# A change to a kernel

A Trainium2 kernel in Tile for eight cores. Each change is traced through the code before it is run; then its result is given, and at the end why.

## The inputs

From the reference program:

~~~python
kernel_name = 'mk_adj_ffn_d1_adj_r2_994187'
~~~

The reference program's inputs, by name, type and shape, before any split over the cores:

~~~text
x: bfloat16 [8192, 128]
adj: bfloat16 [8192, 8192]
L0_gnn_W: bfloat16 [128, 128]
L0_ffn_ln1_w: bfloat16 [128]
L0_ffn_ln2_w: bfloat16 [128]
L0_ffn_wq: bfloat16 [128, 128]
L0_ffn_wk: bfloat16 [64, 128]
L0_ffn_wv: bfloat16 [64, 128]
L0_ffn_wo: bfloat16 [128, 128]
L0_ffn_router_w: bfloat16 [8, 128]
L0_ffn_w1: bfloat16 [8, 341, 128]
L0_ffn_w2: bfloat16 [8, 128, 341]
L0_ffn_w3: bfloat16 [8, 341, 128]
~~~

## The kernel

This version passes the check below.

~~~python
from contextlib import ExitStack
import ml_dtypes
import numpy as np
import concourse.bass as bass
from concourse import mybir
F32 = mybir.dt.float32
F16 = mybir.dt.float16
BF16 = mybir.dt.bfloat16
F8 = mybir.dt.float8e4
ACTF = mybir.ActivationFunctionType
ALU = mybir.AluOpType
AXX = mybir.AxisListType.X
NT, NC, NB = 8192, 8, 8
HID, NE = 341, 8
HF = HID * NE
NK = 22
PAIRS = [(t, e) for e in range(NE) for t in range(NK) if max(128 * t, HID * e) < min(128 * t + 128, HID * e + HID)]
NP = len(PAIRS)
SPLIT = [t for t in range(NK) if 128 * t // HID != min(128 * t + 127, HF - 1) // HID]
assert NP == NK + len(SPLIT)
WHERE = {(t, e): NK + SPLIT.index(t) if t in SPLIT and e > 128 * t // HID else t for t, e in PAIRS}
N_AT = 16
def input_shard_spec():
    return {}
def _tables():
    inv = 1.0 / 10000.0 ** (np.arange(0, 32, 2, dtype=np.float32) / 32)
    fr = np.outer(np.arange(NT, dtype=np.float32), inv)
    emb = np.concatenate([fr, fr], axis=-1).astype(np.float32)
    rope = np.zeros((NC, 128, NB, 2, 128), np.float32)
    for c in range(NC):
        for j, f in enumerate((np.cos, np.sin)):
            rope[c, :, :, j] = np.tile(f(emb[c::8]).T, (4, 1)).reshape(128, NB, 128)
    mask = np.zeros((NC, 128, 2, 2, 2, 32), np.float32)
    k = np.arange(128)
    key = 8 * (k % 16) + k // 16
    for c in range(NC):
        m = (key[:, None] <= 8 * np.arange(16)[None] + c).astype(np.float32)
        mask[c, :, :, 0, :, :16] = m[:, None, None]
        mask[c, :, :, 0, :, 16:] = 1.0
        mask[c, :, :, 1, :, 16:] = m[:, None, None]
    r, cc = np.arange(128)[:, None], np.arange(NC)[:, None, None]
    t, k = np.divmod(np.arange(1024), 128)
    ktok = 8 * (16 * t + k % 16) + k // 16
    neg = np.where(ktok[None, None] <= 8 * r[None] + cc, 0.0, -1e30).astype(ml_dtypes.bfloat16)
    cst = np.zeros((128, NP + 2), np.float32)
    for n, (t, e) in enumerate(PAIRS):
        h = 128 * t + np.arange(128)
        cst[:, n] = (h >= HID * e) & (h < HID * e + HID)
    dup = (np.arange(128) // 32) % 2
    cst[:, NP] = dup
    cst[:, NP + 1] = 1.0 - 2.0 * dup
    return rope.reshape(NC, 128, NB * 256), mask.reshape(NC, 128, 256).astype(ml_dtypes.bfloat16), cst, neg
def _gnn_order():
    t_in = [4.3 + 1.59 * (n + 1) for n in range(4 * NB)]
    s_ok = [1e9] * NB
    free, slot, ready, left = list(range(N_AT)), {}, {}, {}
    todo = [(i, b) for i in range(NB) for b in range(NB)]
    order, t, n = [], 4.3, 0
    while n < 4 * NB or todo:
        if n < 4 * NB and t_in[n] <= t and free:
            i, q = divmod(n, 4)
            slot[i, q] = free.pop(0)
            t += 1.1
            ready[i, q] = t + 1.4
            left[i, q] = 2
            if q == 3:
                s_ok[i] = t + (7.0 if i < NB - 1 else 4.0)
            order.append(("T", i, q))
            n += 1
            continue
        for i, b in todo:
            if ready.get((i, b // 2), 1e9) <= t and s_ok[b] <= t:
                todo.remove((i, b))
                t += 0.55
                order.append(("P", i, b))
                left[i, b // 2] -= 1
                if not left[i, b // 2]:
                    free.append(slot[i, b // 2])
                break
        else:
            t += 0.05
    return order, slot
def kernel(tc, ins, outs):
    nc = tc.nc
    out = outs[0]
    rope_np, mask_np, cst_np, neg_np = _tables()
    rope_d = nc.inline_tensor(rope_np, name="rope_tab")
    mask_d = nc.inline_tensor(mask_np, name="mask_tab")
    cst_d = nc.inline_tensor(cst_np, name="cst_tab")
    neg_d = nc.inline_tensor(neg_np, name="neg_tab")
    id_d = nc.inline_tensor(np.eye(128, dtype=np.float32), name="eye_tab")
    pid = nc.sync.partition_id()
    x_src = ins["x"][:, :].rearrange("(a p c) d -> c p a d", c=NC, p=128)[bass.ds(pid, 1)].rearrange("o p a d -> (o p) a d")
    a_src = ins["adj"][:, :].rearrange("(a p c) j -> c a p j", c=NC, p=128)[bass.ds(pid, 1)]
    rope_src = rope_d[:, :, :][bass.ds(pid, 1)].rearrange("o p (a f) -> (o p) a f", a=NB)
    out_v = out[:, :].rearrange("(a p c) d -> a p c d", p=128, c=NC)
    es = ExitStack()
    with es:
        sb = es.enter_context(tc.sbuf_pool(name="sb", bufs=1))
        wk = wk0 = es.enter_context(tc.sbuf_pool(name="wk", bufs=2))
        ps = es.enter_context(tc.psum_pool(name="ps", bufs=1))
        def ps_s(shape, dt=F32, name="s"):
            return ps.tile(shape, dt, name=name, tag="s", bufs=2)
        def ps_m(shape, dt=F32, name="m"):
            return ps.tile(shape, dt, name=name, tag="m", bufs=1)
        x_bf = sb.tile([128, NB, 128], BF16, name="x_bf")
        nc.sync.dma_start(out=x_bf[:], in_=x_src)
        idf = sb.tile([128, 128], F32, name="idf")
        nc.scalar.dma_start(out=idf[:], in_=id_d[:, :])
        wg_n = sb.tile([128, 128], BF16, name="wg_n")
        nc.scalar.dma_start(out=wg_n[:], in_=ins["L0_gnn_W"][:, :])
        cst = sb.tile([128, NP + 2], F32, name="cst")
        nc.scalar.dma_start(out=cst[:], in_=cst_d[:, :])
        wq_n = sb.tile([128, 128], BF16, name="wq_n")
        nc.scalar.dma_start(out=wq_n[:], in_=ins["L0_ffn_wq"][:, :])
        wkv_n = sb.tile([128, 128], BF16, name="wkv_n")
        nc.scalar.dma_start(out=wkv_n[0:64, :], in_=ins["L0_ffn_wk"][:, :])
        nc.scalar.dma_start(out=wkv_n[64:128, :], in_=ins["L0_ffn_wv"][:, :])
        wo_n = sb.tile([128, 128], BF16, name="wo_n")
        nc.scalar.dma_start(out=wo_n[:], in_=ins["L0_ffn_wo"][:, :])
        rw_n = sb.tile([8, 128], BF16, name="rw_n")
        nc.scalar.dma_start(out=rw_n[:], in_=ins["L0_ffn_router_w"][:, :])
        ln_n = sb.tile([128, 2], BF16, name="ln_n")
        nc.scalar.dma_start(out=ln_n[:, 0:1], in_=ins["L0_ffn_ln1_w"].rearrange("(c o) -> c o", o=1))
        nc.scalar.dma_start(out=ln_n[:, 1:2], in_=ins["L0_ffn_ln2_w"].rearrange("(c o) -> c o", o=1))
        mask = sb.tile([128, 8, 32], BF16, name="mask")
        idb = sb.tile([128, 128], BF16, name="idb")
        nc.vector.tensor_copy(idb[:], idf[:])
        idh = sb.tile([128, 128], F16, name="idh")
        nc.vector.tensor_copy(idh[:], idf[:])
        mhalf = sb.tile([128, 8], F32, name="mhalf")
        nc.gpsimd.memset(mhalf[:], -0.5)
        late = {"e": sb.tile([128, 9], F32, name="ebase")}
        nc.gpsimd.memset(late["e"][:, 0:8], float(np.e))
        nc.gpsimd.memset(late["e"][:, 8:9], -1.0)
        def powm(o, i, n):
            nc.gpsimd.tensor_tensor(o, i, mhalf[:, :n], ALU.pow)
        S_all = [sb.tile([128, NC, 128], F16, name=f"S{a}") for a in range(NB)]
        S_own = [sb.tile([128, 128], F16, name=f"So{a}") for a in range(NB)]
        KV = [sb.tile([128, NC, 192], F16, name=f"KV{a}") for a in range(NB)]
        KV_own = [sb.tile([128, 192], F16, name=f"KVo{a}") for a in range(NB)]
        Kp = [sb.tile([128, 8, 128], F16, name=f"Kp{a}") for a in range(NB)]
        QT = sb.tile([128, NB, 2, 128], F16, name="QT")
        V = [sb.tile([128, 8, 2, 33], F16, name=f"V{a}") for a in range(NB)]
        for a in range(NB):
            nc.gpsimd.memset(V[a][:, :, :, 32:33], 1.0)
        dinv = sb.tile([128, NB], F32, name="dinv")
        x1 = [sb.tile([128, 128], F32, name=f"x1_{a}") for a in range(NB)]
        mvx = sb.tile([128, NB, 2], F32, name="mvx")
        rrx = sb.tile([128, NB, 2], F32, name="rrx")
        R_all = [t[:].bitcast(BF16) for t in S_all]
        yall = sb.tile([128, NB, 4, 32], F16, name="yall")
        lsave = sb.tile([128, NB, 5], F32, name="lsave")
        fine = sb.tile([128, 1], F32, name="fine")
        onef = sb.tile([128, 128], F32, name="onef")
        nc.gpsimd.memset(onef[:], 1.0)
        flag_own = sb.tile([128, 4], F32, name="flag_own")
        flag_all = sb.tile([128, NC, 4], F32, name="flag_all")
        diagP = []
        for t in range(4):
            P = sb.tile([128, 2, 2, 2, 128], BF16, name=f"dP{t}")
            if t:
                nc.gpsimd.memset(P[:].rearrange("p g s h q -> p (g s h) q")[:, :, 0 : 32 * t], 0.0)
            diagP.append(P)
        shared = [t[:] for t in S_all + KV] + [flag_all[:]]
        cc = es.enter_context(tc.collective(replica_groups=[list(range(NC))], shared_outs=shared, sems=4 * NB + 1))
        def allgather(dst, src, slot):
            inc = cc.remote_dma_broadcast_einops(dst, src, remote_sem=cc.sems[slot], repeat="R p f -> S p R f")
            cc.wait_inc(cc.sems[slot], inc, acquire=[dst])
        acc = [ps.tile([128, 4, 128], F32, name=f"acc{i}", tag=f"acc{i}", bufs=1) for i in range(2)]
        acc_started = [False, False]
        def acc_mm(i, lhsT, rhs):
            t = acc[i % 2]
            nc.tensor.matmul(t[:, i // 2, :], lhsT, rhs, start=not acc_started[i % 2], stop=True, skip_group_check=True)
            acc_started[i % 2] = True
        gnn = ExitStack()
        anp = gnn.enter_context(tc.sbuf_pool(name="anp", bufs=3))
        atp = gnn.enter_context(tc.sbuf_pool(name="atp", bufs=1))
        s32 = atp.tile([128, NB, 128], F32, name="s32")
        AT_slots = [atp.tile([128, 2, NC, 128], BF16, name=f"at{i}") for i in range(N_AT)]
        order, slot = _gnn_order()
        WgT = sb.tile([128, 128], BF16, name="WgT")
        pw = ps_m([128, 128], BF16)
        nc.tensor.transpose(pw[:], wg_n[:], idb[:])
        nc.vector.tensor_copy(WgT[:], pw[:])
        mv0 = sb.tile([128, NB, 2], F32, name="mv0")
        for a in range(NB):
            st = wk.tile([128, 6], F32, name="st")
            nc.vector.bn_stats(st[:], x_bf[:, a, :])
            nc.vector.bn_aggr(mv0[:, a, :], st[:])
        ve0 = sb.tile([128, NB], F32, name="ve0")
        nc.vector.tensor_scalar(ve0[:], mv0[:, :, 1], 1e-5, None, ALU.add)
        r0 = sb.tile([128, NB], F32, name="r0")
        powm(r0[:], ve0[:], NB)
        def support(a):
            ln = wk.tile([128, 128], F16, name="ln")
            nc.vector.tensor_scalar(ln[:], x_bf[:, a, :], mv0[:, a, 0:1], r0[:, a : a + 1], ALU.subtract, ALU.mult)
            yield "m"
            pt = ps_m([128, 128], F16)
            nc.tensor.transpose(pt[:], ln[:], idh[:])
            lnT = wk.tile([128, 128], F16, name="lnT")
            nc.vector.tensor_copy(lnT[:], pt[:])
            yield "m"
            pp = ps_m([128, 128])
            nc.tensor.matmul(pp[:], lnT[:], WgT[:], start=True, stop=True)
            nc.vector.tensor_copy(s32[:, a, :], pp[:])
        rs = {}
        def transposes(a, q):
            if q == 0:
                rs[a] = wk.tile([128, 4], F32, name="rs")
            An = anp.tile([128, 2048], BF16, name="An")
            nc.sync.dma_start(out=An[:], in_=a_src[:, a].rearrange("o p j -> (o p) j")[:, q * 2048 : q * 2048 + 2048])
            if q < 3:
                junk = wk.tile([128, 2048], BF16, name="junk", bufs=1)
                nc.scalar.activation(junk[:], An[:], ACTF.Copy, accum_out=rs[a][:, q : q + 1])
            else:
                junk = wk.tile([128, 1024], BF16, name="junk8", bufs=1)
                nc.vector.scalar_tensor_tensor(junk[:], An[:, 0:1024], 1.0, An[:, 1024:2048], ALU.mult, ALU.add, accum_out=rs[a][:, q : q + 1])
            pt = ps_s([128, 2, NC, 128], BF16)
            Av = An[:].rearrange("p (b l c) -> p b c l", b=2, c=NC)
            for b2 in range(2):
                for c in range(NC):
                    nc.tensor.transpose(pt[:, b2, c, :], Av[:, b2, c, :], idb[:])
            at = AT_slots[slot[a, q]]
            nc.vector.tensor_copy(at[:].rearrange("p b c i -> p (b c i)"), pt[:].rearrange("p b c i -> p (b c i)"))
        def degrees(a):
            r3 = wk.tile([128, 1], F32, name="r3")
            nc.vector.tensor_reduce(r3[:], rs[a][:], AXX, ALU.add)
            deg = wk.tile([128, 1], F32, name="deg")
            nc.vector.tensor_scalar(deg[:], r3[:], 1.0, None, ALU.add)
            powm(dinv[:, a : a + 1], deg[:], 1)
        def send_support(a):
            nc.vector.tensor_scalar(S_own[a][:], s32[:, a, :], dinv[:, a : a + 1], None, ALU.mult)
            allgather(S_all[a][:], S_own[a][:], a)
        def product(i, b):
            if b == i:
                acc_mm(i, idh[:], S_own[i][:])
            at = AT_slots[slot[i, b // 2]]
            for c in range(NC):
                acc_mm(i, at[:, b % 2, c, :], S_all[b][:, c, :])
        lnw = sb.tile([128, 2], F32, name="lnw")
        Wn = sb.tile([128, 3, 128], BF16, name="Wn")
        Wr = sb.tile([128, 3, 128], BF16, name="Wr")
        WvT = sb.tile([128, 64], BF16, name="WvT")
        WoT = sb.tile([128, 128], BF16, name="WoT")
        RwT = sb.tile([128, 8], F32, name="RwT")
        def att_weights():
            nc.sync.dma_start(out=mask[:], in_=mask_d[:, :, :][bass.ds(pid, 1)].rearrange("o p l -> (o p) l"))
            nc.vector.tensor_copy(lnw[:], ln_n[:])
            def rot_weights(m, src):
                for u in range(2):
                    wn = Wn[:, m, :].rearrange("c (g u f d) -> c g u f d", g=2, u=2, f=2)[:, :, u]
                    wr = Wr[:, m, :].rearrange("c (g u f d) -> c g u f d", g=2, u=2, f=2)[:, :, u]
                    nc.vector.tensor_copy(wn, src)
                    nc.vector.tensor_scalar(wr[:, :, 0, :], src[:, :, 1, :], -1.0, None, ALU.mult)
                    nc.vector.tensor_copy(wr[:, :, 1, :], src[:, :, 0, :])
            yield "m"
            pt = ps_m([128, 128], BF16)
            nc.tensor.transpose(pt[:], wq_n[:], idb[:])
            qn = wk.tile([128, 128], BF16, name="qn", bufs=1)
            nc.vector.tensor_copy(qn[:], pt[:])
            yield "x"
            qv = qn[:].rearrange("c (g h f d) -> c h g f d", g=2, h=2, f=2)
            for h2 in range(2):
                rot_weights(h2, qv[:, h2])
                yield "m"
            pt = ps_m([128, 128], BF16)
            nc.tensor.transpose(pt[:], wkv_n[:], idb[:])
            qn = wk.tile([128, 128], BF16, name="qn", bufs=1)
            nc.vector.tensor_copy(qn[:], pt[:])
            yield "x"
            rot_weights(2, qn[:, 0:64].rearrange("c (g f d) -> c g f d", g=2, f=2))
            nc.vector.tensor_copy(WvT[:], qn[:, 64:128])
            yield "m"
            pt = ps_m([128, 128], BF16)
            nc.tensor.transpose(pt[:], wo_n[:], idb[:])
            nc.vector.tensor_copy(WoT[:], pt[:])
            yield "m"
            pt = ps_m([128, 8], BF16)
            nc.tensor.transpose(pt[:], rw_n[:], idb[0:8, 0:8])
            nc.vector.tensor_copy(RwT[:], pt[:])
        spare = {"n": 0, "tags": ["m"]}
        def bank(shape, dt=F32):
            spare["n"] += 1
            tag = spare["tags"][spare["n"] % len(spare["tags"])]
            return ps.tile(shape, dt, name="bk", tag=tag, bufs=1)
        def head(a):
            t1 = wk.tile([128, 128], F32, name="t1", bufs=1)
            nc.scalar.activation(t1[:], acc[a % 2][:, a // 2, :], ACTF.Relu, scale=dinv[:, a : a + 1])
            nc.vector.tensor_tensor(x1[a][:], t1[:], x_bf[:, a, :], ALU.add)
            st = wk.tile([128, 6], F32, name="st")
            nc.vector.bn_stats(st[:], x1[a][:])
            nc.vector.bn_aggr(mvx[:, a, :], st[:])
            v2 = wk.tile([128, 2], F32, name="v2")
            nc.gpsimd.tensor_scalar(v2[:, 0:1], mvx[:, a, 1:2], 1.0 + 1e-6, 1e-11, ALU.mult, ALU.add)
            nc.gpsimd.tensor_scalar(v2[:, 1:2], mvx[:, a, 1:2], 1e-5, None, ALU.add)
            powm(rrx[:, a, :], v2[:], 2)
        def tail(a):
            first = a == 0
            early = "twk" not in late
            wk = wk0 if early else late["twk"]
            rp = wk.tile([128, 2, 128], F32, name="rp", bufs=2 if early else 3)
            nc.sync.dma_start(out=rp[:].rearrange("p t l -> p (t l)"), in_=rope_src[:, a])
            hn = wk.tile([128, 128], F32, name="hn", bufs=2 if early else 3)
            spread = nc.vector if a < 2 else nc.gpsimd
            spread.tensor_scalar(hn[:], x1[a][:], mvx[:, a, 0:1], rrx[:, a, 0:1], ALU.subtract, ALU.mult)
            if a >= 2:
                yield "w"
            yield "m"
            pt = bank([128, 128])
            nc.tensor.transpose(pt[:], hn[:], idf[:])
            hT = wk.tile([128, 2, 128], BF16, name="hT", bufs=2 if early else 3)
            nc.scalar.activation(hT[:, 0, :], pt[:], ACTF.Copy, scale=lnw[:, 0:1])
            nc.vector.scalar_tensor_tensor(hT[:, 1, :], pt[:], lnw[:, 0:1], hT[:, 0, :], ALU.mult, ALU.subtract)
            yield "m"
            pn = ps_s([128, 512])[:] if first else bank([128, 512])[:]
            pn = pn[:, 0:384].rearrange("p (m l) -> p m l", m=3)
            for m in (2, 0, 1):
                for u in range(2):
                    nc.tensor.matmul(pn[:, m, :], Wn[:, m, :], hT[:, u, :], start=(u == 0), stop=(u == 1))
            ta = wk.tile([128, 3, 128], F32, name="ta", bufs=2 if early else 3)
            cosb = rp[:, 0:1, :]
            if first:
                nc.vector.tensor_tensor(ta[:, 2, :], pn[:, 2, :], rp[:, 0, :], ALU.mult)
            else:
                nc.vector.tensor_tensor(ta[:], pn, cosb.to_broadcast([128, 3, 128]), ALU.mult)
            if not first:
                yield "m"
            pr = ps_s([128, 512])[:] if first else bank([128, 512])[:]
            prv = pr[:, 0:384].rearrange("p (m l) -> p m l", m=3)
            for m in (2, 0, 1):
                for u in range(2):
                    nc.tensor.matmul(prv[:, m, :], Wr[:, m, :], hT[:, u, :], start=(u == 0), stop=(u == 1))
            for hf in range(2):
                for u in range(2):
                    nc.tensor.matmul(pr[64 * hf : 64 * hf + 64, 384:448], WvT[:], hT[:, u, 64 * hf : 64 * hf + 64], start=(u == 0), stop=(u == 1))
            tb = wk.tile([128, 3, 128], F32, name="tb", bufs=2 if early else 3)
            nc.vector.tensor_tensor(tb[:, 2, :], prv[:, 2, :], rp[:, 1, :], ALU.mult)
            ks = wk.tile([128, 128], F32, name="ks", bufs=2 if early else 3)
            nc.vector.tensor_tensor(ks[:], ta[:, 2, :], tb[:, 2, :], ALU.add)
            (nc.scalar.copy if first else nc.vector.tensor_copy)(KV_own[a][:, 128:192], pr[:, 384:448])
            k16 = wk.tile([128, 128], F16, name="k16", bufs=2 if early else 3)
            spread.tensor_scalar(k16[:], ks[:], cst[:, NP + 1 : NP + 2], None, ALU.mult)
            if a < 2:
                nc.vector.scalar_tensor_tensor(KV_own[a][:, 0:128], ks[:], cst[:, NP : NP + 1], k16[:], ALU.mult, ALU.add)
            else:
                nc.gpsimd.tensor_scalar(ks[:], ks[:], cst[:, NP : NP + 1], None, ALU.mult)
                nc.gpsimd.tensor_tensor(KV_own[a][:, 0:128], ks[:], k16[:], ALU.add)
            allgather(KV[a][:], KV_own[a][:], NB + a)
            if first:
                nc.vector.tensor_tensor(ta[:, 0:2, :], pn[:, 0:2, :], cosb.to_broadcast([128, 2, 128]), ALU.mult)
            nc.vector.tensor_tensor(tb[:, 0:2, :], prv[:, 0:2, :], rp[:, 1:2, :].to_broadcast([128, 2, 128]), ALU.mult)
            spread.tensor_tensor(QT[:, a], ta[:, 0:2, :], tb[:, 0:2, :], ALU.add)
            for _ in range((1, 3)[a] if a < 2 else 6):
                yield "w"
            yield "x"
            nc.vector.tensor_copy(Kp[a][:].rearrange("p s (c r) -> p s c r", c=NC), KV[a][:, :, 0:128].rearrange("p c (s r) -> p s c r", r=16))
            vt = wk.tile([128, 4, 128], F16, name="vt", bufs=2 if early else 3)
            nc.vector.tensor_copy(vt[:].rearrange("p s (c r) -> p s c r", c=NC), KV[a][:, :, 128:192].rearrange("p c (s r) -> p s c r", r=16))
            vts[a] = vt
        vts = {}
        def vtail(a):
            vt = vts[a]
            yield "m"
            pv = bank([128, 4, 128], F16)
            for t in range(4):
                nc.tensor.transpose(pv[:, t, :], vt[:, t, :], idh[:])
            for h in range(2):
                (nc.scalar.copy if a < 3 else nc.vector.tensor_copy)(V[a][:, 4 * h : 4 * h + 4, :, 0:32], pv[:, :, 64 * h : 64 * h + 64].rearrange("p t (g d) -> p t g d", g=2))
        def open_pools():
            late["moe"] = es.enter_context(tc.sbuf_pool(name="moe", bufs=1, reuse_waits="tile"))
            late["twk"] = es.enter_context(tc.sbuf_pool(name="twk", bufs=1, reuse_waits="tile"))
            late["mwk"] = es.enter_context(tc.sbuf_pool(name="mwk", bufs=2, reuse_waits="tile"))
        def moe_weights():
            moe, mwk = late["moe"], late["mwk"]
            wn = []
            for n in ("L0_ffn_w1", "L0_ffn_w3"):
                w = moe.tile([128, NK, 128], BF16, name=n[-2:] + "n")
                nc.vector.memset(w[32:64, NK - 1, :], 0.0)
                nc.vector.memset(w[64:128, NK - 1, :], 0.0)
                src = ins[n][:, :, :].rearrange("e h c -> (e h) c")
                nc.sync.dma_start(out=w[:, 0 : NK - 1, :], in_=src[0 : 128 * (NK - 1)].rearrange("(t p) c -> p t c", p=128))
                nc.sync.dma_start(out=w[0 : HF - 128 * (NK - 1), NK - 1, :], in_=src[128 * (NK - 1) :])
                wn.append(w)
            w2n = moe.tile([128, NK * 128], BF16, name="w2n")
            nc.vector.memset(w2n[:, HF:], 0.0)
            nc.sync.dma_start(out=w2n[:, 0:HF].rearrange("c (e h) -> c e h", e=NE), in_=ins["L0_ffn_w2"][:, :, :].rearrange("e c h -> c e h"))
            late["W1T"] = W1T = moe.tile([128, NK, 128], BF16, name="W1T")
            late["W3T"] = W3T = moe.tile([128, NK, 128], BF16, name="W3T")
            late["W2T"] = W2T = moe.tile([128, NP, 128], BF16, name="W2T")
            late["R_own"] = [moe.tile([128, 128], BF16, name=f"Ro{a}") for a in range(NB)]
            for _ in range(6):
                yield "w"
            yield "m"
            for w, WT in zip(wn, (W1T, W3T)):
                for t0 in range(0, NK, 4):
                    n = min(4, NK - t0)
                    pt = bank([128, 4, 128], BF16)
                    for t in range(n):
                        nc.tensor.transpose(pt[:, t, :], w[:, t0 + t, :], idb[:])
                    nc.vector.tensor_copy(WT[:, t0 : t0 + n, :], pt[:, 0:n, :])
                    yield "m"
            for t0 in range(0, NK, 4):
                n = min(4, NK - t0)
                pt = bank([128, 4, 128], BF16)
                for j in range(n):
                    nc.tensor.transpose(pt[:, j, :], w2n[:, 128 * (t0 + j) : 128 * (t0 + j) + 128], idb[:])
                nc.vector.tensor_copy(W2T[:, t0 : t0 + n, :], pt[:, 0:n, :])
                for t in range(t0, t0 + n):
                    if t in SPLIT:
                        j = NK + SPLIT.index(t)
                        k = PAIRS.index((t, 128 * t // HID))
                        nc.gpsimd.tensor_scalar(W2T[:, j, :], W2T[:, t, :], cst[:, k + 1 : k + 2], None, ALU.mult)
                        nc.gpsimd.tensor_scalar(W2T[:, t, :], W2T[:, t, :], cst[:, k : k + 1], None, ALU.mult)
                yield "m"
        fronts = {}
        def front(a):
            mwk, yb = late["mwk"], ybs[a]
            pt = ps_m([128, 128], F16)
            nc.tensor.transpose(pt[:], yb.rearrange("p h d -> p (h d)"), idh[:])
            yT = mwk.tile([128, 128], F16, name="yT")
            nc.vector.tensor_copy(yT[:], pt[:])
            yr = mwk.tile([128, 128], F32, name="yr")
            nc.vector.tensor_scalar(yr[:], x1[a][:], mvx[:, a, 0:1], rrx[:, a, 1:2], ALU.subtract, ALU.mult)
            yield "w"
            yield "m"
            po = ps_m([128, 128])
            nc.tensor.matmul(po[:], yT[:], WoT[:], start=True, stop=True)
            xa = mwk.tile([128, 128], F32, name="xa")
            nc.vector.tensor_tensor(xa[:], po[:], yr[:], ALU.add)
            sq = mwk.tile([128, 128], F32, name="sq")
            ss = lsave[:, a, 4:5]
            nc.vector.scalar_tensor_tensor(sq[:], xa[:], 1.0, xa[:], ALU.mult, ALU.mult, accum_out=ss)
            ms = mwk.tile([128, 1], F32, name="ms")
            nc.vector.tensor_scalar(ms[:], ss, 1.0 / 128, 1e-6, ALU.mult, ALU.add)
            rf = mwk.tile([128, 1], F32, name="rf")
            powm(rf[:], ms[:], 1)
            yield "w"
            yield "w"
            yield "x"
            base = mwk.tile([128, 128], F32, name="base")
            nc.gpsimd.tensor_tensor(base[:], xa[:], x1[a][:], ALU.add)
            fl = mwk.tile([128, 128], F32, name="fl")
            nc.vector.tensor_scalar(fl[:], xa[:], rf[:], None, ALU.mult)
            yield "w"
            yield "m"
            pf = ps_m([128, 128])
            nc.tensor.transpose(pf[:], fl[:], idf[:])
            fT = mwk.tile([128, 128], F32, name="fT")
            nc.vector.tensor_scalar(fT[:], pf[:], lnw[:, 1:2], None, ALU.mult)
            fTb = mwk.tile([128, 128], F16, name="fTb")
            nc.gpsimd.tensor_copy(fTb[:], fT[:])
            yield "w"
            yield "m"
            pr = ps_m([128, 8])
            nc.tensor.matmul(pr[:], fT[:], RwT[:], start=True, stop=True)
            lg = mwk.tile([128, 8], F32, name="lg")
            nc.vector.tensor_copy(lg[:], pr[:])
            m8 = mwk.tile([128, 8], F32, name="m8")
            nc.vector.max(m8[:], lg[:])
            nm = mwk.tile([128, 1], F32, name="nm")
            nc.vector.tensor_scalar(nm[:], m8[:, 0:1], -1.0, None, ALU.mult)
            yield "w"
            yield "x"
            ex = mwk.tile([128, 8], F32, name="ex")
            Z = mwk.tile([128, 1], F32, name="Z")
            nc.scalar.activation(ex[:], lg[:], ACTF.Exp, bias=nm[:], accum_out=Z[:])
            yield "x"
            em = mwk.tile([128, 8], F32, name="em")
            s2_ = mwk.tile([128, 1], F32, name="s2_")
            nc.vector.scalar_tensor_tensor(em[:], lg[:], m8[:, 1:2], ex[:], ALU.is_ge, ALU.mult, accum_out=s2_[:])
            den = mwk.tile([128, 1], F32, name="den")
            nc.gpsimd.tensor_scalar(den[:], Z[:], 1e-9, s2_[:], ALU.mult, ALU.add)
            gt = mwk.tile([128, 8], F32, name="gt")
            rd = mwk.tile([128, 1], F32, name="rd")
            nc.gpsimd.tensor_tensor(rd[:], den[:], late["e"][:, 8:9], ALU.pow)
            nc.gpsimd.tensor_scalar(gt[:], em[:], rd[:], 0.5, ALU.mult, ALU.mult)
            fronts[a] = fTb, gt, base
        hhs, groups = {}, {}
        def up(a):
            mwk, W1T, W3T = (late[n] for n in ("mwk", "W1T", "W3T"))
            fTb = fronts[a][0]
            hhs[a] = hh = [mwk.tile([128, 2, 128], BF16, name="hh", bufs=NK) for _ in range(NK // 2)]
            groups[a] = 0
            for n in range(NK // 2):
                h = ps.tile([128, 4, 128], F32, name="h13", tag=f"acc{(a + n) % 2}", bufs=1)
                for j in range(2):
                    nc.tensor.matmul(h[:, j, :], W1T[:, 2 * n + j, :], fTb[:], start=True, stop=True)
                for j in range(2):
                    nc.tensor.matmul(h[:, 2 + j, :], W3T[:, 2 * n + j, :], fTb[:], start=True, stop=True)
                yield "A"
                th = mwk.tile([128, 2, 128], F32, name="th")
                nc.scalar.activation(th[:], h[:, 0:2], ACTF.Tanh, scale=0.5)
                qq = mwk.tile([128, 2, 128], F32, name="qq")
                nc.vector.scalar_tensor_tensor(qq[:], th[:], 1.0, h[:, 0:2], ALU.add, ALU.mult)
                yield "A2"
                nc.vector.tensor_tensor(hh[n][:], qq[:], h[:, 2:4], ALU.mult)
                groups[a] = n + 1
                if n < NK // 2 - 1:
                    yield "B"
        def need(e):
            return min(HID * e + HID - 1, HF - 1) // 256 + 1
        def down(a, send=None):
            mwk, W2T, R_own = (late[n] for n in ("mwk", "W2T", "R_own"))
            fTb, gt, prev = fronts[a]
            for e in range(NE):
                pm = ps_m([128, 128], name="pm")
                mine = [k for k in range(NP) if PAIRS[k][1] == e]
                for k in mine:
                    t = PAIRS[k][0]
                    nc.tensor.matmul(pm[:], hhs[a][t // 2][:, t % 2, :], W2T[:, WHERE[PAIRS[k]], :], start=(k == mine[0]), stop=(k == mine[-1]))
                yield "G"
                nxt = R_own[a] if e == NE - 1 else mwk.tile([128, 128], F32, name="mo")
                nc.vector.scalar_tensor_tensor(nxt[:], pm[:], gt[:, e : e + 1], prev[:], ALU.mult, ALU.add)
                prev = nxt
                if e < NE - 1:
                    yield e + 1
            dst, slot = send(a) if send else (R_all[a], 2 * NB + a)
            allgather(dst, R_own[a][:], slot)
            nc.sync.dma_start(out=out_v[a], in_=dst)
        def last_tile(a, fill, rest, check):
            mwk, W1T, W3T, W2T, R_own = (late[n] for n in ("mwk", "W1T", "W3T", "W2T", "R_own"))
            yb = ybs[a]
            wm = ps_s([128, 2, 512])
            def warm(n):
                for _ in range(n):
                    nc.tensor.matmul(wm[:, 0, 0:128], idb[:], idb[:], start=True, stop=True)
            warm(10)
            pt = ps_m([128, 128], F16)
            nc.tensor.transpose(pt[:], yb.rearrange("p h d -> p (h d)"), idh[:])
            rest[0]()
            warm(7)
            yT = mwk.tile([128, 128], F16, name="yT")
            nc.vector.tensor_copy(yT[:], pt[:])
            po = ps_m([128, 128])
            nc.tensor.matmul(po[:], yT[:], WoT[:], start=True, stop=True)
            warm(12)
            xa = mwk.tile([128, 128], F32, name="xa")
            nc.vector.tensor_tensor(xa[:], po[:], late["yr"][:], ALU.add)
            sq = mwk.tile([128, 128], F32, name="sq")
            ss = lsave[:, a, 4:5]
            nc.vector.scalar_tensor_tensor(sq[:], xa[:], 1.0, xa[:], ALU.mult, ALU.mult, accum_out=ss)
            ms = mwk.tile([128, 1], F32, name="ms")
            nc.vector.tensor_scalar(ms[:], ss, 1.0 / 128, 1e-6, ALU.mult, ALU.add)
            rf = mwk.tile([128, 1], F32, name="rf")
            powm(rf[:], ms[:], 1)
            fill(1)
            warm(9)
            next(check)
            fl = mwk.tile([128, 128], F32, name="fl")
            nc.vector.tensor_scalar(fl[:], xa[:], rf[:], None, ALU.mult)
            base = mwk.tile([128, 128], F32, name="base")
            nc.gpsimd.tensor_tensor(base[:], xa[:], x1[a][:], ALU.add)
            pf = ps_m([128, 128])
            nc.tensor.transpose(pf[:], fl[:], idf[:])
            warm(8)
            fTb = mwk.tile([128, 128], F16, name="fTb")
            nc.vector.tensor_scalar(fTb[:], pf[:], lnw[:, 1:2], None, ALU.mult)
            fT = mwk.tile([128, 128], F32, name="fT")
            nc.vector.tensor_scalar(fT[:], pf[:], lnw[:, 1:2], None, ALU.mult)
            def gates():
                pr = ps_m([128, 8])
                nc.tensor.matmul(pr[:], fT[:], RwT[:], start=True, stop=True)
                lg = mwk.tile([128, 8], F32, name="lg")
                nc.vector.tensor_copy(lg[:], pr[:])
                m8 = mwk.tile([128, 8], F32, name="m8")
                nc.vector.max(m8[:], lg[:])
                fill(1)
                df = mwk.tile([128, 8], F32, name="df")
                nc.vector.tensor_scalar(df[:], lg[:], m8[:, 0:1], None, ALU.subtract)
                ex = mwk.tile([128, 8], F32, name="ex")
                nc.gpsimd.tensor_tensor(ex[:], late["e"][:, 0:8], df[:], ALU.pow)
                yield
                em = mwk.tile([128, 8], F32, name="em")
                s2_ = mwk.tile([128, 1], F32, name="s2_")
                Z = mwk.tile([128, 1], F32, name="Z")
                nc.vector.tensor_reduce(Z[:], ex[:], AXX, ALU.add)
                nc.vector.scalar_tensor_tensor(em[:], lg[:], m8[:, 1:2], ex[:], ALU.is_ge, ALU.mult, accum_out=s2_[:])
                yield
                den = mwk.tile([128, 1], F32, name="den")
                nc.vector.scalar_tensor_tensor(den[:], Z[:], 1e-9, s2_[:], ALU.mult, ALU.add)
                rd = mwk.tile([128, 1], F32, name="rd")
                nc.vector.reciprocal(rd[:], den[:])
                gt = mwk.tile([128, 8], F32, name="gt")
                nc.vector.tensor_scalar(gt[:], em[:], rd[:], None, ALU.mult)
                late["gt"] = gt
            G = gates()
            hhs = []
            banks = {}
            state = {"k": 0, "prev": None, "mo": 0}
            where = (("o", "m", "acc0", "acc1", "s"), (0, 0, 1, 1, 2, 2, 3, 4))
            def bank_of(e):
                b = where[1][e]
                if b not in banks:
                    tag = where[0][b]
                    banks[b] = ps_s([128, 8, 128])[:, 0:4] if tag == "s" else ps.tile([128, 4, 128], F32, name="pm", tag=tag, bufs=1)[:]
                return banks[b][:, e % 2, :]
            def down(avail):
                while state["k"] < NP and PAIRS[state["k"]][0] < avail:
                    t, e = PAIRS[state["k"]]
                    first = state["k"] == 0 or PAIRS[state["k"] - 1][1] != e
                    end = state["k"] == NP - 1 or PAIRS[state["k"] + 1][1] != e
                    nc.tensor.matmul(bank_of(e), hhs[t // 4][:, t % 4, :], W2T[:, WHERE[t, e], :], start=first, stop=end)
                    state["k"] += 1
            def gate(upto):
                while state["mo"] <= upto:
                    e = state["mo"]
                    nxt = mwk.tile([128, 128], F32, name=f"mo{e % 2}")
                    w = late["gt"][:, e : e + 1]
                    if e in (0, 2, 4):
                        nc.scalar.activation(nxt[:], bank_of(e), ACTF.Copy, scale=w)
                    elif e < 6:
                        nc.vector.scalar_tensor_tensor(nxt[:], bank_of(e), w, state["prev"][:], ALU.mult, ALU.add)
                        if e < 5:
                            nc.gpsimd.tensor_tensor(base[:], nxt[:], base[:], ALU.add)
                    elif e == 6:
                        nc.vector.scalar_tensor_tensor(nxt[:], bank_of(e), w, base[:], ALU.mult, ALU.add)
                        nc.vector.tensor_tensor(nxt[:], nxt[:], state["prev"][:], ALU.add)
                    else:
                        nc.vector.scalar_tensor_tensor(R_own[a][:], bank_of(e), w, state["prev"][:], ALU.mult, ALU.add)
                    state["prev"] = nxt
                    state["mo"] += 1
            for g, t0 in enumerate(range(0, NK, 4)):
                n = min(4, NK - t0)
                if g in (0, 3):
                    h = [ps.tile([128, 4, 128], F32, name="hl", tag=f"acc{u}", bufs=1)[:] for u in range(2)]
                else:
                    h = ps_s([128, 2, 4, 128], name="hl")
                    h = [h[:, u] for u in range(2)]
                sl = wk.tile([128, 2, 2, 2, 128], BF16, name="P", bufs=3)
                sl = sl[:].rearrange("p g s h q -> p (g s h q)").bitcast(F32).rearrange("p (t q) -> p t q", t=4)
                for u, W in enumerate((W1T, W3T)):
                    for j in range(n):
                        nc.tensor.matmul(h[u][:, j, :], W[:, t0 + j, :], fTb[:], start=True, stop=True)
                    if u == (g not in (0, 3)):
                        nc.scalar.activation(sl[:, 0:n, :], h[0][:, 0:n, :], ACTF.Silu)
                if g == 0:
                    next(G)
                if g == 2:
                    next(check)
                if g >= 2:
                    down(4 * (g - 1))
                hh = diagP[g // 2][:, g % 2].rearrange("p s h q -> p (s h) q")
                nc.vector.tensor_tensor(hh[:, 0:n, :], sl[:, 0:n, :], h[1][:, 0:n, :], ALU.mult)
                hhs.append(hh)
                if g == 2:
                    fill(100)
                    next(G)
                if g == 3:
                    next(G, None)
                if g >= 4:
                    gate((3, 5)[g - 4])
            down(NK)
            gate(NE - 1)
            next(check, None)
            allgather(R_all[a], R_own[a][:], 2 * NB + a)
            nc.sync.dma_start(out=out_v[a], in_=R_all[a])
        def check_rows():
            lf = lsave[:].rearrange("p a h -> p (a h)")
            lo = wk.tile([128, 5 * NB], F32, name="lo", bufs=1)
            nc.vector.tensor_scalar(lo[:], lf, 1e-30, None, ALU.is_ge)
            hi = wk.tile([128, 5 * NB], F32, name="hi", bufs=1)
            nc.vector.scalar_tensor_tensor(hi[:], lf, 1e36, lo[:], ALU.is_le, ALU.mult, accum_out=fine[:])
            bad = wk.tile([128, 1], F32, name="bad", bufs=1)
            nc.vector.tensor_scalar(bad[:], fine[:], 5 * NB - 0.5, None, ALU.is_lt)
            yield "m"
            pb = ps_m([128, 1])
            nc.tensor.matmul(pb[:], onef[:], bad[:], start=True, stop=True)
            nc.vector.tensor_copy(flag_own[:], pb[:].to_broadcast([128, 4]))
            allgather(flag_all[:], flag_own[:], 3 * NB)
            yield "x"
            fs = wk.tile([1, 1], F32, name="fs", bufs=1)
            nc.vector.tensor_reduce(fs[:], flag_all[0:1, :, 0], AXX, ALU.add)
            late["flag"] = fi = sb.tile([1, 1], mybir.dt.int32, name="fi")
            nc.vector.tensor_copy(fi[:], fs[:])
        def with_maximum():
            flat = [t[:].rearrange("p g s h q -> p (g s h q)") for t in diagP]
            neg = flat[0]
            nc.sync.dma_start(out=neg, in_=neg_d[:, :, :][bass.ds(pid, 1)].rearrange("o p l -> (o p) l"))
            def rows(a, g, h2, kg):
                sc = ps_s([128, 512])
                gs = slice(64 * g, 64 * g + 64)
                nc.tensor.matmul(sc[:], QT[gs, a, h2, :], Kp[kg // 2][gs, 4 * (kg % 2) : 4 * (kg % 2) + 4, :], start=True, stop=True)
                if kg < 2 * a:
                    return sc[:]
                sm = flat[1].bitcast(F32)
                nc.vector.tensor_tensor(sm, sc[:], neg[:, 512 * (kg - 2 * a) : 512 * (kg - 2 * a) + 512], ALU.add)
                return sm
            for a in range(NB):
                n = 2 * a + 2
                gm = wk.tile([128, 4, 16], F32, name="gm", bufs=1)
                for g in range(2):
                    for h2 in range(2):
                        for kg in range(n):
                            nc.vector.tensor_reduce(gm[:, 2 * g + h2, kg : kg + 1], rows(a, g, h2, kg), AXX, ALU.max)
                mx = wk.tile([128, 4], F32, name="mx", bufs=1)
                nc.vector.tensor_reduce(mx[:], gm[:, :, 0:n], AXX, ALU.max)
                nm = wk.tile([128, 4], F32, name="nmx", bufs=1)
                nc.vector.tensor_scalar(nm[:], mx[:], -SC, None, ALU.mult)
                O = ps.tile([128, 4, 33], F32, name="O", tag="o", bufs=1)
                for g in range(2):
                    for h2 in range(2):
                        for kg in range(n):
                            h = 2 * g + h2
                            P = wk.tile([128, 2, 2, 2, 128], BF16, name="P", bufs=3)
                            P = P[:].rearrange("p g s h q -> p (g s h q)")
                            nc.scalar.activation(P[:, 0:512], rows(a, g, h2, kg), ACTF.Exp, scale=SC, bias=nm[:, h : h + 1])
                            pt = ps_m([128, 4, 128], BF16)
                            for t in range(4):
                                nc.tensor.transpose(pt[:, t, :], P[:, 128 * t : 128 * t + 128], idb[:])
                            PT = flat[2 + kg % 2][:, 0:512].rearrange("p (t q) -> p t q", t=4)
                            nc.vector.tensor_copy(PT, pt[:])
                            for t in range(4):
                                nc.tensor.matmul(O[:, h, :], PT[:, t, :], V[kg // 2][:, 4 * (kg % 2) + t, g, :], start=(h == 0 and kg == 0 and t == 0), stop=True, skip_group_check=True)
                rl = wk.tile([128, 4], F32, name="rl")
                nc.vector.reciprocal(rl[:], O[:, :, 32])
                yb = yall[:, a]
                nc.vector.tensor_tensor(yb, O[:, :, 0:32], rl[:].rearrange("p (h o) -> p h o", o=1).to_broadcast([128, 4, 32]), ALU.mult)
                ybs[a] = yb
                for _ in front(a):
                    pass
                again = lambda a: (KV[a][:].rearrange("p c f -> p (c f)")[:, 0:1024].rearrange("p (c f) -> p c f", c=NC).bitcast(BF16), 3 * NB + 1 + a)
                for _ in up(a):
                    pass
                for _ in down(a, again):
                    pass
        SC = float(32.0**-0.5)
        def scores(a, s0):
            diag = s0 >= 8 * a
            q0 = 16 * (s0 - 8 * a) if diag else 0
            sc = ps_s([128, 2, 2, 2, 128])
            for s2 in range(2):
                s = s0 + s2
                for g in range(2):
                    gs = slice(64 * g, 64 * g + 64)
                    nc.tensor.matmul(sc[:, g, s2, :, q0:], Kp[s // 8][gs, s % 8, :], QT[gs, a, :, q0:], start=True, stop=True)
            P = diagP[q0 // 32] if diag else wk.tile([128, 2, 2, 2, 128], BF16, name="P", bufs=3)
            Pf = P[:].rearrange("p g s h q -> p (g s h) q")
            nc.scalar.activation(Pf[:, :, q0:], sc[:].rearrange("p g s h q -> p (g s h) q")[:, :, q0:], ACTF.Exp, scale=SC)
            return P
        def causal(s0, a, P):
            if s0 >= 8 * a:
                q0 = 16 * (s0 - 8 * a)
                Pf = P[:].rearrange("p g s h q -> p (g s h) q")
                nc.vector.tensor_tensor(Pf[:, :, q0 : q0 + 32], Pf[:, :, q0 : q0 + 32], mask[:], ALU.mult)
        ybs = {}
        cur = {}
        def values(a, s0, P):
            while ("vtail", s0 // 8) not in ended:
                run(("vtail",))
            if s0 == 0:
                cur["O"] = ps.tile([128, 4, 33], F32, name="O", tag="o", bufs=1)
            O = cur["O"]
            for s2 in range(2):
                s = s0 + s2
                for g in range(2):
                    for h2 in range(2):
                        nc.tensor.matmul(
                            O[:, 2 * g + h2, :], P[:, g, s2, h2, :], V[s // 8][:, s % 8, g, :],
                            start=(s == 0 and g == 0 and h2 == 0), stop=True, skip_group_check=True,
                        )
            if s0 == 8 * a + 6:
                finish.append((a, O))
        finish = []
        def normalise(defer=None):
            while finish:
                a, O = finish.pop()
                rl = wk.tile([128, 4], F32, name="rl")
                nc.vector.reciprocal(rl[:], O[:, :, 32])
                if defer is None:
                    nc.vector.tensor_copy(lsave[:, a, 0:4], O[:, :, 32])
                yb = yall[:, a]
                nc.vector.tensor_tensor(yb, O[:, :, 0:32], rl[:].rearrange("p (h o) -> p h o", o=1).to_broadcast([128, 4, 32]), ALU.mult)
                ybs[a] = yb
                if defer is not None:
                    defer.append(lambda: nc.vector.tensor_copy(lsave[:, a, 0:4], O[:, :, 32]))
                    continue
        ended, started, gens = set(), set(), []
        pos = 0
        left = {i: NB for i in range(NB)}
        def start(kind, i, make):
            if (kind, i) not in started:
                started.add((kind, i))
                gens.append([kind, i, make(), {"up": "B", "down": 0}.get(kind, "x")])
        def run(kinds, m=1):
            for it in [it for it in gens if it[0] in kinds and it not in hold]:
                if it[3] == "m":
                    if not m:
                        continue
                    m -= 1
                if it[0] == "up" and it[3] != m:
                    continue
                if it[0] == "down" and (it[3] == "G") != (m == "G"):
                    continue
                if it[0] == "down" and m != "G" and (it[1] not in ready_groups or ready_groups[it[1]] < need(it[3]) or busy):
                    continue
                if it[0] == "down":
                    busy.append(1)
                try:
                    it[3] = next(it[2])
                except StopIteration:
                    gens.remove(it)
                    ended.add((it[0], it[1]))
            return m
        ready_groups, older, busy, hold = {}, {}, [], []
        late_steps = []
        def gnn_step():
            nonlocal pos
            if pos == len(order):
                return False
            k, i, j = order[pos]
            pos += 1
            if k == "P":
                product(i, j)
                left[i] -= 1
                if not left[i]:
                    head(i)
                return True
            transposes(i, j)
            for a in range(NB):
                if a < 2 or ("sup", a - 2) in ended:
                    start("sup", a, lambda: support(a))
            if ("sup", NB - 1) in ended:
                start("attw", 0, att_weights)
            run(("sup", "attw"))
            todo, late_steps[:] = list(late_steps), []
            for f in todo:
                f()
            if j == 3:
                degrees(i)
                if i == NB - 1:
                    send_support(i)
                else:
                    late_steps.append(lambda: send_support(i))
            return True
        def start_tails():
            for a in range(NB):
                n = 3 if "twk" in late else 2
                if not left[a] and (a < n or ("tail", a - n) in ended):
                    start("tail", a, lambda: tail(a))
                if ("tail", a) in ended:
                    start("vtail", a, lambda: vtail(a))
        def tails():
            return all(("vtail", i) in ended for i in range(NB))
        def posts():
            if pos < len(order):
                return
            if ("w", 0) not in started:
                gnn.close()
                open_pools()
                spare["tags"] = ["m", "acc0", "acc1"]
                start("w", 0, moe_weights)
            ready = ("w", 0) in ended
            if ready:
                spare["tags"] = ["m"]
            for a in range(NB):
                if a in ybs and a < NB - 1 and (a == 0 or ("front", a - 1) in ended) and (a < 2 or ("down", a - 2) in ended):
                    start("front", a, lambda: front(a))
                if ready and ("front", a) in ended and (a == 0 or ("up", a - 1) in ended):
                    start("up", a, lambda: up(a))
                if ("up", a) in started and (a == 0 or ("down", a - 1) in ended):
                    start("down", a, lambda: down(a))
        manual = ExitStack()
        manual.enter_context(tc.manual_schedule(engines={mybir.EngineType.PE, mybir.EngineType.Activation, mybir.EngineType.DVE, mybir.EngineType.Pool, mybir.EngineType.SP}))
        def side():
            start_tails()
            n = len(spare["tags"])
            if cur_a[0] in (0, NB):
                return run(("w",), run(("vtail", "tail", "front"), n))
            m = run(("vtail",), 1)
            far = [it for it in gens if it[0] == "tail" and it[1] > cur_a[0] + 1]
            hold[:] = far
            m = run(("tail",), m)
            hold[:] = []
            m = run(("front",), m)
            hold[:] = [it for it in gens if it[0] == "tail" and it not in far] + far[2:]
            m = run(("tail",), m)
            hold[:] = []
            return run(("w",), min(n - 1 + m, 1))
        cur_a = [NB]
        while ("tail", 0) not in ended:
            gnn_step()
            if not left[0]:
                gnn_step()
            posts()
            side()
        quanta = [(a, s0) for a in range(NB) for s0 in range(0, 8 * a + 8, 2)]
        pend = []
        for a, s0 in quanta:
            while ("tail", a) not in ended:
                gnn_step()
                posts()
                side()
            cur_a[0] = a
            if pend:
                causal(*pend[-1])
            ready_groups.update(older)
            older.update(groups)
            busy.clear()
            run(("up",), "A")
            run(("up",), "A2")
            P = scores(a, s0)
            posts()
            todo = pend.pop(0) if len(pend) == 2 else None
            first = todo and todo[0] == 0
            if todo and not first:
                values(todo[1], todo[0], todo[2])
                normalise()
            pend.append((s0, a, P))
            spare_m = side()
            gnn_step()
            run(("up",), "B")
            busy.clear()
            if spare_m:
                run(("down",), "D")
                busy.clear()
                run(("down",), "G")
            if first:
                values(todo[1], todo[0], todo[2])
            if a == NB - 1 and ("up", a - 1) in ended and 8 * a - 4 <= s0 < 8 * a + 6:
                wt = ps.tile([128, 128], F32, name="wt", tag="acc0", bufs=1)
                for _ in range(3):
                    nc.tensor.matmul(wt[:], idb[:], idb[:], start=True, stop=True)
        causal(*pend[-1])
        sl0 = wk.tile([128, 1], F32, name="sl0", bufs=1)
        nc.scalar.activation(sl0[:], mhalf[:, 0:1], ACTF.Silu)
        late["yr"] = yr = late["mwk"].tile([128, 128], F32, name="yr")
        nc.vector.tensor_scalar(yr[:], x1[NB - 1][:], mvx[:, NB - 1, 0:1], rrx[:, NB - 1, 1:2], ALU.subtract, ALU.mult)
        for s_, a_, P_ in pend:
            values(a_, s_, P_)
        rest = []
        normalise(rest)
        def fill(n):
            for _ in range(n):
                if ("down", NB - 2) in ended:
                    break
                ready_groups.update(groups)
                busy.clear()
                run(("down",), "G")
                run(("front",), 1)
                run(("up",), "A")
                run(("up",), "A2")
                busy.clear()
                run(("down",), "D")
                busy.clear()
                run(("down",), "G")
                posts()
                run(("up",), "B")
        busy.clear()
        run(("down",), "G")
        last_tile(NB - 1, fill, rest, check_rows())
        manual.close()
        anybad = nc.values_load(late["flag"][0:1, 0:1], min_val=0, max_val=1024)
        with tc.If(anybad > 0):
            with_maximum()
~~~

## The check

Each version is built for the chip and then run in the instruction-level simulator with its race detector on. The run must end, and the outputs must be finite and agree with the reference within bounds. A version can fail by a data race, a semaphore race, a deadlock, NaN or inf, wrong values, a read of memory that it has not written, or a refusal by the build. The simulator fills memory that was never written with NaN and refuses most reads of bytes that still belong to an earlier tile. Tile gives a tile its slot at its first write; tiles of one tag take their slots in the order in which the code first writes them, while other ready work may be reordered; a deadlock over slots is found when the kernel is built. The race detector takes semaphore waits and drains, with what follows from them, as order. Queue order serves between TensorE's matmuls and transposes, except in the row-tile case below; on another engine it does not order a compute instruction's write after an earlier compute instruction's read, whatever the distance. It also counts as data races, when nothing orders them, two engines on one PSUM bank and 32-partition quadrant, reads included; two matmuls from different row tiles of one tiling mode into one bank and quadrant; and two Pool instructions in which different Q7 cores both read or both write the same 16 partitions, the cores being counted from each operand's start partition. A wait on an engine's compute instruction covers its earlier compute instructions. Most reads of SBUF or PSUM bytes last written under another tensor's name are refused, padding included.

## Change 1, to the kernel above

~~~diff
--- before.py
+++ after.py
@@ -311,6 +311,8 @@
             nc.tensor.transpose(pt[:], hn[:], idf[:])
             hT = wk.tile([128, 2, 128], BF16, name="hT", bufs=2 if early else 3)
             nc.scalar.activation(hT[:, 0, :], pt[:], ACTF.Copy, scale=lnw[:, 0:1])
+            if len(spare["tags"]) > 1:
+                yield "x"
             nc.vector.scalar_tensor_tensor(hT[:, 1, :], pt[:], lnw[:, 0:1], hT[:, 0, :], ALU.mult, ALU.subtract)
             yield "m"
             pn = ps_s([128, 512])[:] if first else bank([128, 512])[:]
~~~

### Trace

1. The diff has one hunk, in `tail(a)`. A conditional `yield "x"` goes between the ScalarE read of `pt` (writes `hT[:, 0, :]`) and the VectorE read of `pt` (writes `hT[:, 1, :]`). It applies while `spare["tags"]` is `["m", "acc0", "acc1"]`. Touched: the `bank` tile `pt` (bufs=1 per tag) and `hT`. No shape, semaphore or operand changes.

2. Lifetime of `pt`. Previously its transpose and both reads were issued in one generator step. Now `pt` stays open until the tail's next step. Question: can another step first write a tile of the same tag in between? `bank` rotates by `spare["n"] % 3` (0 is m, 1 is acc0, 2 is acc1), but `front` calls `ps_m` directly, always tag m.

3. When are there three tags? `posts` sets them once `pos == len(order)`. Running `_gnn_order`: P steps start at about 19.8; the 16 slots are full after T 18, so T 19 waits. The last T ends near 62.95 with 32 products done. Then come (0,6) to (4,6), (5,2), (5,3), (5,4), (0,7). That leaves 23: (1,7) to (4,7), (5,5) to (5,7), rows 6 and 7.

4. Loop until tail 0 ends, two products per pass once `left[0]` is 0: five passes, starting with (0,7),(1,7), leave 14. Bank counts: tail0 pt 1, tail1 pt 2, pn 3. (tail0's pn and pr use `ps_s`.)

5. Quanta of a=0 (Q1-Q4) leave 10; one extra pass for tail 1 leaves 9; the eight quanta of a=1 (Q5-Q12) leave 1; Q13, which is (2,0), leaves 0. Banks: tail1 pr 4, vtail0 5, tail2 6, 7, 8, vtail1 9, tail3 10, 11, 12, vtail2 13. All of these have one tag, so the new yield does not fire.

6. Q14: `posts` opens the pools, starts `w` and front 0. In `side`, front 0 runs its first step (tag m, completed) and yields "w". Tail 4 takes its "m": bank 14, 14 % 3 = 2, acc1, and stops at the new yield. Tail 5 goes to "w"; `w` is in its waits. Q15: front 0 goes to "m"; tail 4 resumes and reads acc1; tail 5 goes to "m". Nothing took acc1, so this first trip is clean.

7. Q16: front 0 spends the only m on `po`; tails 4 and 5 wait; tail 3 ends. Q17: vtail 3 goes to "m", front 0 to its second "w", tail 4 takes bank 15 for `pn`. Q18: vtail 3 takes bank 16, front 0 goes to "x". Q19: front 0 issues `base` and `fl`, yields "w"; tail 4 takes bank 17 for `pr`.

8. Q20: front 0 goes from "w" to "m" without spending m. Tail 5, in the far group, spends it: `pt = bank([128, 128])` is number 18, 18 % 3 = 0, tag m. The transpose and ScalarE copy are issued and the generator stops at the new `yield "x"`. `w` passes its last wait and issues no bank.

9. Q21, `cur_a[0]` = 2: tail 5 is above `cur_a + 1`, so it is held in the first tail run. `m = run(("front",), m)` comes earlier than the far run. Front 0 is at "m" with m = 1 and issues `pf = ps_m([128, 128])`, `nc.tensor.transpose(pf[:], fl[:], idf[:])`, then VectorE `fT` from `pf`. Only afterwards is tail 5 resumed to issue its `scalar_tensor_tensor` on `pt`.

10. Dependencies: tag m has one slot. The transpose into `pf` needs tail 5's `pt` released, which needs that VectorE read. `manual_schedule` lists PE and DVE, so code order holds; on VectorE the read stands behind `fT`, which needs `pf`. The Trainium skill's PSUM page describes the VectorE queue as strict FIFO, so the later read cannot overtake. PE waits for VectorE and VectorE waits for PE: a cycle.

11. Other places. `hT` is one tile with its own slots, and the second half is still written before its matmuls, so no unwritten read arises. The bank 14 case closed in step 6. No PSUM race comes first, since the slot wait is what blocks.

12. Forecast: the certain fault is the slot cycle on tag m between tail 5's open `pt` and front 0's `pf`, found while the kernel is built. It precedes any numerical result.

Verdict before the run: it deadlocks (chance of passing: 4 in 100).

### Result

The version deadlocked.

~~~text
concourse.bass_interp.DeadlockException: Deadlock detected!
Tile m_2390 (needed by I-2391, InstMatmult from kernel.py::450) is waiting for a slot of tag 'm' (without tag= or offset=, a tile's tag is its name) of pool 'ps' (bufs=1); all of that tag's slots are held by bk_2372.
If the tiles on a line above must be live at the same time, raise bufs= for their tag or give some of them another tag.
Core 0, ins I-2393, InstTensorScalarPtr from kernel.py::452 deadlocked waiting for instruction I-2391, InstMatmult from kernel.py::450 to complete in instruction I-2393
Core 0, ins I-2395, InstTensorCopy from kernel.py::454 deadlocked waiting for instruction I-2393, InstTensorScalarPtr from kernel.py::452 to complete in instruction I-2395
Core 0, ins I-2396, InstTensorScalarPtr from kernel.py::316 deadlocked waiting for instruction I-2393, InstTensorScalarPtr from kernel.py::452 to start in instruction I-2396
Core 0, ins I-2398, InstMatmult from kernel.py::402 deadlocked waiting for instruction I-2391, InstMatmult from kernel.py::450 to start in instruction I-2398
Core 0, ins I-2399, InstMatmult from kernel.py::402 deadlocked waiting for instruction I-2398, InstMatmult from kernel.py::402 to start in instruction I-2399
Core 0, ins I-2400, InstMatmult from kernel.py::402 deadlocked waiting for instruction I-2398, InstMatmult from kernel.py::402 to start in instruction I-2400
Core 0, ins I-2401, InstMatmult from kernel.py::402 deadlocked waiting for instruction 
~~~

## Trying a fix

Steps 8 to 10 found this. `m_2390` is `pf`, `bk_2372` is tail 5's bank 18; I-2391 (line 450) awaits its slot, while its missing reader I-2396 (line 316) stands behind I-2393 (line 452). A repair must never yield with `pt` open on tag m.

~~~diff
--- before.py
+++ after.py
@@ -312,5 +312,5 @@
             hT = wk.tile([128, 2, 128], BF16, name="hT", bufs=2 if early else 3)
             nc.scalar.activation(hT[:, 0, :], pt[:], ACTF.Copy, scale=lnw[:, 0:1])
-            if len(spare["tags"]) > 1:
+            if spare["n"] % len(spare["tags"]):
                 yield "x"
             nc.vector.scalar_tensor_tensor(hT[:, 1, :], pt[:], lnw[:, 0:1], hT[:, 0, :], ALU.mult, ALU.subtract)
~~~

With three tags the yield now fires only for acc0 or acc1, which `front` never takes; with one tag the remainder is 0. The risk is rotation: before the tail resumes, `w` adds at most one bank and one shared "m" adds another, so the third, which would reuse the tag, comes later. `up` takes acc tags only after `side` has resumed the tail. Later passes shift slightly, leaving a modest risk. Chance of passing: 88 in 100.

The patched version passed the check.

The pass confirms that yields with `pt` open on `acc0` or `acc1` are safe here; the patched version was not run on a chip. The patch cures the fault: it gives up the split for banks on tag `m` and keeps it for banks on `acc0` and `acc1`. "A repair must never yield with `pt` open on tag m" is too strong: holding `front` back until the tail resumed would also break the ring.

## Why change 1 failed

The deciding rule comes from the code and the message: with `bufs=1` and manual order, a tile's last reader must be issued before the next first write of its tag, if anything ahead of that reader depends on this write. Before the change, the transpose and both reads of `pt` were issued in one generator step, so no other generator could ask for the tag in between.

On a chip. The build stops while the instructions are being ordered, so no program exists and nothing reaches a chip.

The trace in hindsight. The forecast was right. Steps 8 to 10 decided it, and they hold: the order recounts to 32 products when the last T ends, nine more before the 23 left, then 14, 10, 9, 1 and 0, and bank 18 falls on tag `m`.

The failing run bears out step 10: the later VectorE read cannot overtake `fT`, for it waits for `fT` to start. The message does not name the tail index, so tail 5 rests on the trace's count. The patched version bears out step 6 as well: a tail may yield on an acc bank, since nothing takes that bank before the tail resumes.

To carry over. When a yield is inserted between two reads of a single-slot PSUM tile under a manual schedule, list which other generators may first write that tag before resumption, and check whether the remaining reader is queued behind something that needs their tile. Include direct users of the tag, such as `ps_m`, beside the rotating `bank`.
